# A change to a kernel

A Trainium2 kernel in raw Bass. Each change is traced through the code before it is run; then its result is given, and at the end why.

## The inputs

From the reference program:

~~~python
kernel_name = 'mk_adj_preln_d1_adj_r2_78daf7'
_drawn_inputs = setup_inputs
def setup_inputs(seed: int=0):
    np.random.seed(seed)
    _w = jnp.asarray
    def _rec_inputs():
        import jax
        import jax.numpy as jnp
        _gk = jax.random.key(seed)
        x = -0.0002928 + 1 * jax.random.normal(jax.random.fold_in(_gk, 1), (4096, 256), jnp.float32)
        _a = jax.random.bernoulli(jax.random.fold_in(_gk, 2), 0.000488281, (4096, 4096))
        _a = jnp.logical_or(_a, jnp.swapaxes(_a, -1, -2))
        _a = jnp.logical_or(_a, jnp.eye(4096, dtype=bool))
        adj = _a.astype(jnp.int32)
        return (x, adj)
    x, adj = _rec_inputs()
    def _L0_gnn_setup():
        import jax, jax.numpy as jnp
        import numpy as np
        N_X, N_NEIGH, D_IN, D_HID, D_OUT = (4096, 4096, 256, 32, 128)
        NEG_BIG = -9000000000000000.0
        key = jax.random.key(seed)
        ks = jax.random.split(key, 16)
        s_in = 1.0 / np.sqrt(D_IN)
        s_hid = 1.0 / np.sqrt(D_HID)
        return {'x': jax.random.normal(ks[0], (N_X, D_IN), jnp.float32), 'neigh': jax.random.normal(ks[1], (N_NEIGH, D_IN), jnp.float32), 'adj': jax.random.randint(ks[2], (N_X, N_NEIGH), 0, 2, jnp.int32), 'Wx1': jax.random.uniform(ks[3], (D_IN, D_HID), jnp.float32, -s_in, s_in), 'bx1': jnp.zeros((D_HID,), jnp.float32), 'Wx2': jax.random.uniform(ks[4], (D_HID, D_HID), jnp.float32, -s_hid, s_hid), 'bx2': jnp.zeros((D_HID,), jnp.float32), 'Wn1': jax.random.uniform(ks[5], (D_IN, D_HID), jnp.float32, -s_in, s_in), 'bn1': jnp.zeros((D_HID,), jnp.float32), 'Wn2': jax.random.uniform(ks[6], (D_HID, D_HID), jnp.float32, -s_hid, s_hid), 'bn2': jnp.zeros((D_HID,), jnp.float32), 'Wv': jax.random.uniform(ks[7], (D_IN, D_OUT), jnp.float32, -s_in, s_in), 'bv': jnp.zeros((D_OUT,), jnp.float32), 'Wfx': jax.random.uniform(ks[8], (D_IN, D_OUT), jnp.float32, -s_in, s_in), 'bfx': jnp.zeros((D_OUT,), jnp.float32)}
    _L0_gnn_all = _L0_gnn_setup()
    _L0_gnn_in = {k: v for k, v in _L0_gnn_all.items() if k in ('neigh', 'Wx1', 'bx1', 'Wx2', 'bx2', 'Wn1', 'bn1', 'Wn2', 'bn2', 'Wv', 'bv', 'Wfx', 'bfx')}
    del _L0_gnn_all
    return {'x': x, 'adj': adj, 'L0_gnn_neigh': _L0_gnn_in['neigh'], 'L0_gnn_Wx1': _L0_gnn_in['Wx1'], 'L0_gnn_bx1': _L0_gnn_in['bx1'], 'L0_gnn_Wx2': _L0_gnn_in['Wx2'], 'L0_gnn_bx2': _L0_gnn_in['bx2'], 'L0_gnn_Wn1': _L0_gnn_in['Wn1'], 'L0_gnn_bn1': _L0_gnn_in['bn1'], 'L0_gnn_Wn2': _L0_gnn_in['Wn2'], 'L0_gnn_bn2': _L0_gnn_in['bn2'], 'L0_gnn_Wv': _L0_gnn_in['Wv'], 'L0_gnn_bv': _L0_gnn_in['bv'], 'L0_gnn_Wfx': _L0_gnn_in['Wfx'], 'L0_gnn_bfx': _L0_gnn_in['bfx']}
def setup_inputs(seed=0):
    import zlib
    import numpy as np
    out = dict(_drawn_inputs(seed))
    spreads = {'L0_gnn_bx1': (0.0, 2.0),
     'L0_gnn_bx2': (0.0, 0.585),
     'L0_gnn_bn1': (0.0, 2.0),
     'L0_gnn_bn2': (0.0, 2.0),
     'L0_gnn_bv': (0.0, 0.1),
     'L0_gnn_bfx': (0.0, 0.1)}
    factors = {'L0_gnn_Wx1': 8.0, 'L0_gnn_Wx2': 8.0, 'L0_gnn_Wn1': 8.0, 'L0_gnn_Wn2': 8.0}
    for name, (base, spread) in spreads.items():
        noise = np.random.default_rng([zlib.crc32(name.encode()), seed]).standard_normal(out[name].shape)
        drawn = base * np.exp(spread * noise) if base else spread * noise
        out[name] = jnp.asarray(drawn.astype(out[name].dtype))
    for name, factor in factors.items():
        out[name] = (out[name] * factor).astype(out[name].dtype)
    return out
~~~

## The kernel

This version passes the check below. Parts that the changes do not touch are left out, as marked.

~~~python
from contextlib import ExitStack
import concourse.bass as bass
from concourse import mybir
FP32 = mybir.dt.float32
FP32R = mybir.dt.float32r
BF16 = mybir.dt.bfloat16
INT32 = mybir.dt.int32
ALU = mybir.AluOpType
ACT = mybir.ActivationFunctionType
AX = mybir.AxisListType
P = 128
N_X, N_NEIGH, D_IN, D_HID, D_OUT = 4096, 4096, 256, 32, 128
KT = D_IN // P
BANK = 512
GROUP = BANK
TILES = GROUP // P
GROUPS = N_X // GROUP
NEIGH_GROUPS = N_NEIGH // GROUP
CHUNK = 2 * BANK
CHUNKS = N_NEIGH // CHUNK
STEPS = GROUPS * TILES * CHUNKS
GSTEPS = TILES * CHUNKS
BLOCKS = N_NEIGH // P
EPS = 1e-5
MASKED = -float(2 ** 53)
SLOPE = 0.01
RISE = 99.0
LOAD = 2
ADJ_RING = 4
HI_RING = 3
MASK_RING = 3
DMA_RING = 1024
CONSTS_IN = 16 * 4, 16 * 3
B2_IN = 16 * 2
WIDE_IN = 16 * 2
EXP_LAG = CHUNKS + 1
HALF = 2 * CHUNK
HALVES = N_NEIGH // HALF
BACK_LAG = GSTEPS + 3
COPY_LAG = BACK_LAG + GSTEPS + 1
FIN_LAG = COPY_LAG
SUM_LAG = GSTEPS + EXP_LAG + 1
END = STEPS + FIN_LAG - GSTEPS + 2
X_LOAD, X_STATS, X_AGGR = -8, -7, -3
X_RSTD = (-3, -3, -2, -1)
X_NORM = (1, 1, 3, 3)
X_TURN = 6
X_FIRST = 8
X_TANH = 11
X_SECOND = 12
X_STACK = 13
X_WIDE, X_LEFT = 15, 18
X_LEFT_LOAD, X_SUM = 4, 9
X_RIGHT = 6
V_START, V_STRIDE = 1, 2
POOL_MASKS = BACK_LAG
WARM_UP = 12
NEWTON = 3
NEWTON_OPS = 2 + 4 * NEWTON
def build(nc, x, adj, neigh, wx1, bx1, wx2, bx2, wn1, bn1, wn2, bn2, wv, bv, wfx, bfx, out):
    with ExitStack() as ctx:
        def sb(name, shape, dt):
            return ctx.enter_context(nc.sbuf_tensor(name, shape, dt))
        def sem(name):
            return ctx.enter_context(nc.semaphore(name))
# ... lines 66 to 73 left out
        pt_lo = sb("pt_lo", [P, 2, GROUP], FP32R)
        agg = sb("agg", [P, GROUP], FP32)
        x_right = sb("x_right", [P, TILES, D_OUT], FP32)
        x_left = sb("x_left", [P, TILES * D_OUT], FP32)
        x_rows = sb("x_rows", [P, TILES, D_IN], FP32)
        x_rows_t = sb("x_rows_t", [P, KT, GROUP], FP32)
        w_fx = sb("w_fx", [P, KT, D_OUT], FP32)
        b_fx = sb("b_fx", [P, 1, D_OUT], FP32)
        ident = sb("ident", [P, P], FP32)
        b_v = sb("b_v", [P, 1, D_OUT], FP32)
        ident_bf16 = sb("ident_bf16", [P, P], BF16)
        top = sb("top", [P, 2, CHUNKS], FP32)
        neg_top = sb("neg_top", [P, 2, 1], FP32)
        sums = sb("sums", [P, 2, TILES, HALVES], FP32)
        row_sum = sb("row_sum", [P, TILES], FP32)
        inv_sum = sb("inv_sum", [P, 2, TILES], FP32)
        w1_x = sb("w1_x", [P, KT, D_HID], FP32)
        w2_x = sb("w2_x", [D_HID, P], FP32)
        b1 = sb("b1", [P, 2], FP32)
        b2 = sb("b2", [P, 2], FP32)
        stats = sb("stats", [P, TILES, 6], FP32)
        mean_var = sb("mean_var", [P, TILES, 2], FP32)
        var_eps = sb("var_eps", [P, TILES], FP32)
        factor = sb("factor", [P, TILES], FP32)
        rstd = sb("rstd", [P, TILES], FP32)
        def scratch(buffer, start, *shape):
            n = 1
            for s in shape:
                n *= s
            ap = scores[:, buffer, start:start + n]
            names = " ".join(f"d{i}" for i in range(len(shape)))
            sizes = {f"d{i}": s for i, s in enumerate(shape)}
            return ap.rearrange(f"p ({names}) -> p {names}", **sizes)
        rows = scratch(4, 0, 2, TILES, D_IN)
        hidden = scratch(4, 2048, 2, GROUP)
        w1_n = scratch(4, 3072, KT, P)
        w2_n = scratch(4, 3328, D_HID)
        x_ahead = scratch(5, 3072, TILES, D_IN)
        w_v = scratch(5, 0, KT, D_OUT)
        hidden_stack = pt_hi[:, 0:2, :]
        w2_stack = pt_lo[:, 0, 0:P]
        rows_t = scores[:, 6:8, :].rearrange("p a (g n) -> p (a g) n", n=KT * GROUP)
        ps = ctx.enter_context(nc.psum_tensor("ps_scores", [P, 2, CHUNK], FP32))
        pt = ctx.enter_context(nc.psum_tensor("ps_turned", [P, 2, BANK], FP32))
        pa = ctx.enter_context(nc.psum_tensor("ps_product", [P, 2, BANK], FP32))
        ps_hidden, ps_value = pa[:, 0, :], pt
        ps_att = [ps[:, 1, BANK:CHUNK], pa[:, 1, :]]
        consts_in, b2_in = [sem("consts_in_neigh"), sem("consts_in_x")], sem("b2_in")
        wide_in = [sem("wide_in_neigh"), sem("wide_in_x")]
        rows_in = [sem("rows_in0"), sem("rows_in1")]
        made = sem("made")
        fills = sem("fills")
        turned = sem("turned")
        turned_out = sem("turned_out")
        first_done = sem("first_done")
        hidden_done = sem("hidden_done")
        hidden_hi, hidden_lo = sem("hidden_hi"), sem("hidden_lo")
        w2_hi, w2_done = sem("w2_hi"), sem("w2_done")
        wide_done = sem("wide_done")
        second_done = sem("second_done")
        att_hi, att_out = sem("att_hi"), sem("att_out")
        v_hi_done, v_lo_done = sem("v_hi_done"), sem("v_lo_done")
        stats_done, aggr_done = sem("stats_done"), sem("aggr_done")
        joined, pool_joined = sem("joined"), sem("pool_joined")
        newton = sem("newton")
        x_rows_in, x_ahead_in = sem("x_rows_in"), sem("x_ahead_in")
        x_left_in = sem("x_left_in")
        x_summed = sem("x_summed")
        x_normed = sem("x_normed")
        x_turned, x_turned_out = sem("x_turned"), sem("x_turned_out")
        x_first, x_hidden = sem("x_first"), sem("x_hidden")
        x_second, x_att_hi, x_att = sem("x_second"), sem("x_att_hi"), sem("x_att")
        x_wide, left_done, left_out = sem("x_wide"), sem("left_done"), sem("left_out")
        adj_ready = [sem(f"adj_ready{i}") for i in range(ADJ_RING // LOAD)]
        mask_done = sem("mask_done")
        scored = sem("scored")
        risen = sem("risen")
        masked = sem("masked")
        leaked = sem("leaked")
        top_done = sem("top_done")
        exp_done = sem("exp_done")
        block_turned = sem("block_turned")
        hi_done, lo_done = sem("hi_done"), sem("lo_done")
        block_used = sem("block_used")
# ... lines 158 to 164 left out
        def wait(engine, semaphore, value):
            if value > 0:
                engine.wait_ge(semaphore, value)
        def x_due(s, stage):
            e = (s - stage) // GSTEPS + 1
            return e if (s - stage) % GSTEPS == 0 and 1 <= e < GROUPS else 0
        def x_bank(e):
            return pa[:, (e + 1) % 2, :] if e else ps[:, 1, 0:BANK]
        def value_due(s):
            v = (s - V_START) // V_STRIDE
            return v if (s - V_START) % V_STRIDE == 0 and 0 <= v < NEIGH_GROUPS else None
        def right_due(s):
            b = s - FIN_LAG - X_RIGHT
            return b // GSTEPS + 1 if b >= 0 and b % GSTEPS == 0 and b // GSTEPS < GROUPS - 1 else None
        def chunk_of(s):
            return s // GSTEPS % 2, s // CHUNKS % TILES, s % CHUNKS
        def v_halves(v, half):
            return half[:, v * TILES:(v + 1) * TILES, :].rearrange("p t d -> p (t d)")
        @block.sync
        def _(sp):
# ... lines 185 to 187 left out
            def load_neigh(e):
                par = e % 2
                sp.dma_start(rows[:, par], neigh_tiles[:, bass.ds(e * TILES, TILES), :]).then_inc(rows_in[par], 16)
            def load_x_rows(e):
                sp.dma_start(x_rows[:, :, :], x_tiles[:, bass.ds(e * TILES, TILES), :]).then_inc(x_rows_in, 16)
            def load_x_left(g):
                sp.dma_start(x_left.rearrange("p (t d) -> p t d", d=D_OUT),
                             x_tiles[:, bass.ds(g * TILES, TILES), 0:D_OUT]).then_inc(x_left_in, 16)
            def load_x_right(g):
                sp.dma_start(x_right[:, :, :],
                             x_tiles[:, bass.ds(g * TILES, TILES), D_OUT:2 * D_OUT]).then_inc(x_right_in, 16)
            load_neigh(0)
            for k in range(KT):
                sp.dma_start(w1_n[:, k].rearrange("p (r h) -> p r h", h=D_HID),
                             wn1[k * P:(k + 1) * P, :].rearrange("p (r h) -> p r h", r=1).to_broadcast(
                                 [P, P // D_HID, D_HID])).then_inc(consts_in[0], 16)
            sp.dma_start(b1[:, 0:1], bn1.rearrange("(r p a) -> r p a", r=1, a=1).to_broadcast(
                [P // D_HID, D_HID, 1])).then_inc(consts_in[0], 16)
            load_neigh(1)
            load_x_rows(0)
            sp.dma_start(w2_n, wn2.rearrange("(r p) h -> r p h", r=1).to_broadcast(
                [P // D_HID, D_HID, D_HID])).then_inc(consts_in[0], 16)
            sp.dma_start(w1_x[:, :, :], wx1.rearrange("(k p) h -> p k h", p=P)).then_inc(consts_in[1], 16)
            sp.dma_start(b1[0:D_HID, 1:2], bx1.rearrange("(p a) -> p a", a=1)).then_inc(consts_in[1], 16)
            sp.dma_start(w2_x.rearrange("p (r h) -> p r h", h=D_HID),
                         wx2.rearrange("p (a h) -> p a h", a=1).to_broadcast([D_HID, P // D_HID, D_HID])).then_inc(
                consts_in[1], 16)
            sp.dma_start(x_ahead, x_tiles[:, TILES:2 * TILES, :]).then_inc(x_ahead_in, 16)
            for side, c in enumerate((bn2, bx2)):
                sp.dma_start(b2[:, side:side + 1],
                             c.rearrange("(r p a) -> r p a", r=1, a=1).to_broadcast([P // D_HID, D_HID, 1])).then_inc(
                    b2_in, 16)
            for e in range(2, NEIGH_GROUPS):
                sp.wait_ge(turned, KT * (e - 1))
                load_neigh(e)
            for side, w, b, w_in, b_in in ((1, w_fx, b_fx, wfx, bfx), (0, w_v, b_v, wv, bv)):
                sp.dma_start(w[:, :, :], w_in.rearrange("(k p) d -> p k d", p=P)).then_inc(wide_in[side], 16)
                sp.dma_start(b[:, :, :], b_in.rearrange("(a b d) -> a b d", a=1, b=1).to_broadcast([P, 1, D_OUT])
                             ).then_inc(wide_in[side], 16)
            load_x_left(0)
            load_x_right(0)
            sp.wait_ge(x_turned, KT)
            load_x_rows(1)
            def store_left(e):
                sp.wait_ge(left_done, e + 1)
                sp.dma_start(out_tiles[:, bass.ds(e * TILES, TILES), 0:D_OUT],
                             x_left.rearrange("p (t d) -> p t d", d=D_OUT)).then_inc(left_out, 16)
            def step(s):
                if e := x_due(s, X_LOAD):
                    sp.wait_ge(x_turned, KT * e)
                    load_x_rows(e)
                if s == 3:
                    store_left(0)
                if e := x_due(s, X_LEFT):
                    store_left(e)
                if e := x_due(s, X_LEFT_LOAD):
                    sp.wait_ge(left_out, 16 * e)
                    load_x_left(e)
                if (s - FIN_LAG - 2) % GSTEPS == 0 and s >= FIN_LAG + 2:
                    g0 = (s - FIN_LAG - 2) // GSTEPS
                    g = g0
                    sp.wait_ge(right_done, g + 1)
                    sp.dma_start(out_tiles[:, bass.ds(g * TILES, TILES), D_OUT:2 * D_OUT],
                                 x_right[:, :, :]).then_inc(right_out, 16)
                    if g0 < GROUPS - 1:
                        sp.wait_ge(right_out, 16 * (g + 1))
                        load_x_right(g + 1)
            for s in range(END):
                step(s)
            sp.wait_ge(right_done, GROUPS)
            sp.dma_start(out_tiles[:, (GROUPS - 1) * TILES:GROUPS * TILES, D_OUT:2 * D_OUT],
                         x_right[:, :, :]).then_inc(right_out, 16)
            sp.wait_ge(left_out, 16 * GROUPS)
            sp.wait_ge(right_out, 16 * GROUPS)
        @block.gpsimd
        def _(pool):
            pool.memset(ident[:, :], 0.0).then_inc(fills, 1)
            pool.memset(ident_bf16[:, :], 0.0).then_inc(fills, 1)
            pool.wait_ge(fills, 2)
            pool.affine_select(out=ident[:, :], in_=ident[:, :], compare_op=ALU.not_equal, fill=1.0,
                               base=0, pattern=[[-1, P]], channel_multiplier=1).then_inc(made, 1)
            pool.affine_select(out=ident_bf16[:, :], in_=ident_bf16[:, :], compare_op=ALU.not_equal, fill=1.0,
                               base=0, pattern=[[-1, P]], channel_multiplier=1).then_inc(made, 1)
            def left_sum(e, h):
                pool.wait_ge(x_left_in, 16 * (e + 1))
                half = x_left.rearrange("p (t d) -> p t d", d=D_OUT)[:, h * TILES // 2:(h + 1) * TILES // 2]
                pool.tensor_tensor(half, half, b_fx[:, :, :].to_broadcast([P, TILES // 2, D_OUT]), ALU.add).then_inc(
                    x_summed, 1)
            def right_sum(g, h):
                pool.wait_ge(x_right_in, 16 * (g + 1))
                half = x_right[:, h * TILES // 2:(h + 1) * TILES // 2, :]
                pool.tensor_tensor(half, half, b_v[:, :, :].to_broadcast([P, TILES // 2, D_OUT]), ALU.add).then_inc(
                    right_summed, 1)
            def rstd_of(e, i):
                done = NEWTON_OPS * e
                if i == 0:
# ... lines 284 to 290 left out
                    pool.tensor_scalar(rstd.bitcast(INT32)[:, :], var_eps.bitcast(INT32)[:, :], -0.5,
                                       float(0x5f3759df), ALU.mult, ALU.add).then_inc(newton, 1)
                else:
                    done = done + 2 + 4 * (i - 1)
                    pool.wait_ge(newton, done)
# ... lines 296 to 305 left out
            def load_adj(n, tile):
                i, c = n % ADJ_RING, n % CHUNKS
                pool.dma_start(adj_in[:, i:i + LOAD, :].rearrange("p a n -> p (a n)"),
                               adj[bass.ds(tile * P, P), c * CHUNK:(c + LOAD) * CHUNK]).then_inc(
                    adj_ready[i // LOAD], 16)
# ... lines 311 to 320 left out
            def step(s):
                if POOL_MASKS <= s < STEPS:
                    parity, tile, c = chunk_of(s)
                    pool.wait_ge(risen, s + 1)
                    half = scores[:, parity * TILES + tile, c * CHUNK + BANK:(c + 1) * CHUNK]
                    pool.tensor_tensor(half, half, mask[:, s % MASK_RING, BANK:CHUNK], ALU.add).then_inc(masked, 1)
                n = s - LOAD + 2 + ADJ_RING
                if n % LOAD == 0 and ADJ_RING <= n < STEPS:
                    pool.wait_ge(mask_done, n - ADJ_RING + LOAD)
                    load_adj(n, n // CHUNKS)
                for i in range(2):
                    if e := x_due(s, X_SUM + i):
                        left_sum(e, i)
                for i in range(2):
                    if (g := right_due(s - i)) is not None:
                        right_sum(g, i)
                for i in range(NEWTON + 1):
                    if e := x_due(s, X_RSTD[i]):
                        rstd_of(e, i)
# ... lines 340 to 342 left out
        def _(act):
            def turned_copy(q):
                for k in range(KT):
                    act.wait_ge(turned, KT * q + k + 1)
                    act.activation(rows_t[:, bass.ds(q, 1), k * GROUP:(k + 1) * GROUP].rearrange("p a n -> p (a n)"),
                                   pt[:, k], ACT.Copy).then_inc(turned_out, 1)
            def neigh_step(e):
                q = e
                par = e % 2
                if e == NEIGH_GROUPS - 2:
                    x_tanh(0, x_bank(0))
                if e < NEIGH_GROUPS - 1:
                    turned_copy(q + 1)
                act.wait_ge(first_done, q + 1)
                wait(act, hidden_lo, q - 1)
                act.activation(hidden[:, par], ps_hidden, ACT.Tanh, bias=b1[:, 0:1]).then_inc(hidden_done, 1)
                act.wait_ge(hidden_done, q + 1)
                wait(act, second_done, q - 1)
                act.activation(hidden_stack[:, par], hidden[:, par], ACT.Copy).then_inc(hidden_hi, 1)
                if e == 1:
                    act.wait_ge(consts_in[1], CONSTS_IN[1])
                    for k in range(KT):
                        x_turned_copy(0, k, ps[:, 1 - k, 0:BANK])
            def x_turned_copy(e, k, bank):
                act.wait_ge(x_turned, KT * e + k + 1)
                if k == 0:
                    wait(act, x_wide, e)
                act.activation(x_rows_t[:, k, :], bank, ACT.Relu).then_inc(x_turned_out, 1)
            def x_tanh(e, bank):
                act.wait_ge(x_first, e + 1)
                wait(act, agg_turned, e - 2)
                act.activation(agg[0:D_HID, :], bank[0:D_HID, :], ACT.Tanh, bias=b1[0:D_HID, 1:2]).then_inc(x_hidden, 1)
            turned_copy(0)
            act.wait_ge(consts_in[0], CONSTS_IN[0])
            for e in range(NEIGH_GROUPS):
                neigh_step(e)
            def hi(s, u):
                b = s - BACK_LAG
                if not 0 <= b < STEPS:
                    return
                j = 2 * b + u
                act.wait_ge(block_turned, j + 1)
                if b == 0:
                    act.wait_ge(second_done, NEIGH_GROUPS)
                if 2 * b + u >= HI_RING:
                    act.wait_ge(block_used, j - HI_RING + 1)
                act.activation(pt_hi[:, (2 * b + u) % HI_RING], pt[:, u], ACT.Copy).then_inc(hi_done, 1)
            def aggregate(s):
                b = s - COPY_LAG
                if b >= 0 and b % GSTEPS == 0 and b // GSTEPS < GROUPS:
                    g = b // GSTEPS
                    act.wait_ge(block_used, (g + 1) * BLOCKS)
                    wait(act, agg_turned, g)
                    act.wait_ge(x_second, min(GROUPS, g + 3))
                    act.activation(agg[:, :], pa[:, g % 2], ACT.Copy).then_inc(agg_out, 1)
            def rise(s):
                if s >= STEPS:
                    return
                parity, tile, c = chunk_of(s)
                act.wait_ge(scored, s + 1)
                if s == GSTEPS:
                    act.wait_ge(second_done, NEIGH_GROUPS)
                if s == GSTEPS + CHUNKS:
                    act.wait_ge(v_lo_done, NEIGH_GROUPS)
                if tile == 0 and s >= 2 * GSTEPS:
                    act.wait_ge(block_turned, (s // GSTEPS - 2) * BLOCKS + (c + 1) * BLOCKS // CHUNKS)
                act.activation(scores[:, parity * TILES + tile, c * CHUNK:(c + 1) * CHUNK], ps[:, s % 2],
                               ACT.Relu, scale=RISE).then_inc(risen, 1)
            def power(s):
                e = s - EXP_LAG
                if 0 <= e < STEPS and e % 2 == 0:
                    parity, tile, c = chunk_of(e)
                    if c == 0:
                        act.wait_ge(top_done, e // CHUNKS + 1)
                        if tile == 0 and e >= 2 * GSTEPS:
                            act.wait_ge(sums_done, e // GSTEPS - 1)
                    cols = scores[:, parity * TILES + tile, c * CHUNK:c * CHUNK + HALF]
                    act.activation(cols, cols, ACT.Exp, bias=neg_top[:, tile % 2, :],
                                   accum_out=sums[:, parity, tile, c // 2:c // 2 + 1]).then_inc(exp_done, 1)
            def side(s):
                if value_due(s - 1) is not None:
                    v = value_due(s - 1)
                    act.wait_ge(wide_done, v + 1)
                    act.activation(v_halves(v, v_hi), ps_value[:, v % 2], ACT.Copy).then_inc(v_hi_done, 1)
                for k in range(KT):
                    if e := x_due(s, X_TURN + k):
                        x_turned_copy(e, k, x_bank(e))
                if e := x_due(s, X_TANH):
                    x_tanh(e, x_bank(e))
            def step(s):
                hi(s, 0)
                aggregate(s)
                rise(s)
                hi(s, 1)
                power(s)
                side(s)
            for s in range(END):
                step(s)
        @block.vector
        def _(dve):
            def x_stats(e, i, rows_of_x=x_rows):
                if rows_of_x is x_rows:
                    dve.wait_ge(x_rows_in, 16 * (e + 1))
                else:
                    dve.wait_ge(x_ahead_in, 16)
                wait(dve, aggr_done, e)
                dve.bn_stats(stats[:, i, :], rows_of_x[:, i, :]).then_inc(stats_done, 1)
            def x_aggr(e):
                dve.wait_ge(stats_done, TILES * (e + 1))
                wait(dve, x_normed, TILES * e)
                wait(dve, newton, NEWTON_OPS * e)
                dve.sem_inc(joined, 1)
                for i in range(TILES):
                    last = dve.bn_aggr(mean_var[:, i, :], stats[:, i, :])
                last.then_inc(aggr_done, 1)
            def att_high(par, q):
                dve.wait_ge(second_done, q + 1)
                dve.tensor_scalar(neib[:, bass.ds(q * GROUP, GROUP)], ps_att[par], b2[:, 0:1], None,
                                  ALU.add).then_inc(att_hi, 1)
            def att_low(par, q):
                dve.wait_ge(att_hi, q + 1)
                for p in (D_HID, 3 * D_HID):
                    part = neib[p:p + D_HID, bass.ds(q * GROUP, GROUP)]
                    last = dve.scalar_tensor_tensor(part, ps_att[par][p:p + D_HID, :], b2[p:p + D_HID, 0:1],
                                                    part.bitcast(FP32), ALU.add, ALU.subtract)
                last.then_inc(att_out, 1)
            def neigh_step(e):
                q = e
                par = e % 2
                if e == 1:
                    for i in range(TILES):
                        x_normalise(0, i)
                    x_aggr(1)
                if e == NEIGH_GROUPS - 1:
                    x_stack_high(0, 0, x_bank(0))
                    x_stack_low(0, 0, x_bank(0))
                if e == NEIGH_GROUPS - 1:
                    for n in range(2):
                        mask_of(n)
                first = e == 0
                if not first:
                    att_high(1 - par, q - 1)
                dve.wait_ge(hidden_hi, q + 1)
                low = hidden_stack[P // 2:P, par]
                dve.tensor_tensor(low, hidden[P // 2:P, par], low.bitcast(FP32), ALU.subtract).then_inc(hidden_lo, 1)
                if not first:
                    att_low(1 - par, q - 1)
            def x_normalise(e, i):
                dve.wait_ge(x_rows_in, 16 * (e + 1))
                dve.wait_ge(newton, NEWTON_OPS * (e + 1))
                dve.tensor_scalar(x_rows[:, i, :], x_rows[:, i, :], mean_var[:, i, 0:1],
                                  rstd[:, i:i + 1], ALU.subtract, ALU.mult).then_inc(x_normed, 1)
            def x_stack_high(e, par, bank):
                dve.wait_ge(x_second, e + 1)
                wait(dve, scored, GSTEPS * (e - 1))
                dve.tensor_scalar(xs[:, par, :], bank, b2[:, 1:2], None, ALU.add).then_inc(x_att_hi, 1)
            def x_stack_low(e, par, bank):
                dve.wait_ge(x_att_hi, e + 1)
                low = xs[P // 2:P, par, :]
                dve.scalar_tensor_tensor(low, bank[P // 2:P, :], b2[P // 2:P, 1:2], low.bitcast(FP32),
                                         ALU.add, ALU.subtract).then_inc(x_att, 1)
            def x_left_out(e, bank):
                dve.wait_ge(x_summed, 2 * (e + 1))
                dve.wait_ge(x_wide, e + 1)
                dve.tensor_tensor(x_left[:, :], bank, x_left[:, :], ALU.add).then_inc(left_done, 1)
            def value_low(v):
                dve.wait_ge(v_hi_done, v + 1)
                dve.tensor_tensor(v_halves(v, v_lo), ps_value[:, v % 2], v_halves(v, v_hi).bitcast(FP32),
                                  ALU.subtract).then_inc(v_lo_done, 1)
            for i in range(TILES):
                x_stats(0, i)
            x_aggr(0)
            dve.wait_ge(consts_in[0], CONSTS_IN[0])
            w2_wide = w2_stack.rearrange("p (c h) -> p c h", h=D_HID)
            w2_copies = w2_n.rearrange("p (c h) -> p c h", c=1).to_broadcast([P, P // D_HID, D_HID])
            dve.tensor_copy(w2_wide, w2_copies).then_inc(w2_hi, 1)
            dve.wait_ge(w2_hi, 1)
            for p in (D_HID, 3 * D_HID):
                part = w2_wide[p:p + D_HID]
                last = dve.tensor_tensor(part, w2_copies[p:p + D_HID], part.bitcast(FP32), ALU.subtract)
            last.then_inc(w2_done, 1)
            for i in range(TILES):
                x_stats(1, i, x_ahead)
            dve.wait_ge(b2_in, B2_IN)
            def mask_of(n):
                k = n
                dve.wait_ge(adj_ready[n % ADJ_RING // LOAD], 16 * (n // ADJ_RING + 1))
                if n >= MASK_RING:
                    dve.wait_ge(scored, n - MASK_RING + 1)
                if n - MASK_RING >= POOL_MASKS:
                    dve.wait_ge(masked, n - MASK_RING + 1 - POOL_MASKS)
                dve.tensor_scalar(mask[:, n % MASK_RING, :], adj_in[:, n % ADJ_RING, :], 0.0, MASKED, ALU.is_le,
                                  ALU.mult).then_inc(mask_done, 1)
            def lo(s, u):
                b = s - BACK_LAG
                if not 0 <= b < STEPS:
                    return
                j = 2 * b + u
                dve.wait_ge(hi_done, j + 1)
                if b == 0:
                    dve.wait_ge(second_done, NEIGH_GROUPS)
                if 2 * b + u >= 2:
                    dve.wait_ge(block_used, j - 1)
                dve.tensor_tensor(pt_lo[:, u], pt[:, u], pt_hi[:, (2 * b + u) % HI_RING].bitcast(FP32),
                                  ALU.subtract).then_inc(lo_done, 1)
            def leak(s):
                n = s - 1
                if not 0 <= n < STEPS:
                    return
                parity, tile, c = chunk_of(n)
                cols = scores[:, parity * TILES + tile, c * CHUNK:(c + 1) * CHUNK]
                dve.wait_ge(risen, n + 1)
                if n >= POOL_MASKS:
                    dve.wait_ge(masked, n + 1 - POOL_MASKS)
                if c:
                    dve.wait_ge(leaked, n)
                start = top[:, tile % 2, c - 1:c] if c else -3.0e38
                if c == 0 and n >= 2 * CHUNKS:
                    dve.wait_ge(top_done, n // CHUNKS - 1)
                dve.sem_inc(joined, 1)
                dve.tensor_tensor_reduce(cols, ps[:, n % 2], cols, SLOPE, start, ALU.add, ALU.max,
                                         top[:, tile % 2, c:c + 1]).then_inc(leaked, 1)
            def negate(s):
                n = s - 1
                if not 0 <= n < STEPS or n % CHUNKS != CHUNKS - 1:
                    return
                dve.wait_ge(leaked, n + 1)
                if n >= 2 * CHUNKS:
                    dve.wait_ge(exp_done, (n // CHUNKS - 1) * HALVES)
                dve.tensor_scalar(neg_top[:, n // CHUNKS % 2, :], top[:, n // CHUNKS % 2, CHUNKS - 1:CHUNKS],
                                  -1.0, None, ALU.mult).then_inc(top_done, 1)
            def neigh_rest(s):
                if value_due(s - 2) is not None:
                    value_low(value_due(s - 2))
                if s == 1:
                    att_high(1, NEIGH_GROUPS - 1)
                    att_low(1, NEIGH_GROUPS - 1)
            def x_work(s):
                for i in range(TILES):
                    if e := x_due(s, X_STATS + i):
                        x_stats(e, i)
                    if e := x_due(s, X_NORM[i]):
                        x_normalise(e, i)
                if e := x_due(s, X_AGGR):
                    x_aggr(e)
                if e := x_due(s, X_STACK):
                    x_stack_high(e, e % 2, x_bank(e))
                if e := x_due(s, X_STACK + 1):
                    x_stack_low(e, e % 2, x_bank(e))
                if s == 1:
                    x_left_out(0, pa[:, 0, :])
                if e := x_due(s, X_LEFT):
                    x_left_out(e, x_bank(e))
            def close(s):
                b = s - SUM_LAG
                if b >= 0 and b % GSTEPS == 0 and b // GSTEPS < GROUPS:
                    g = b // GSTEPS
                    parity = g % 2
                    dve.wait_ge(exp_done, (g + 1) * TILES * HALVES)
                    if b:
                        dve.wait_ge(sums_done, g)
                    dve.reduce_sum(row_sum[:, :], sums[:, parity], axis=AX.X).then_inc(row_sum_done, 1)
                    dve.wait_ge(row_sum_done, g + 1)
                    if b:
                        dve.wait_ge(right_done, g)
                    dve.reciprocal(inv_sum[:, parity, :], row_sum[:, :]).then_inc(sums_done, 1)
                b = s - FIN_LAG
                if b >= 0 and b % GSTEPS < 2 and b // GSTEPS < GROUPS:
                    g = b // GSTEPS
                    parity = g % 2
                    if b % GSTEPS == 0:
                        dve.wait_ge(agg_turned, g + 1)
                        dve.wait_ge(sums_done, g + 1)
                        dve.wait_ge(right_summed, 2 * (g + 1))
                    for i in range(b % GSTEPS * TILES // 2, (b % GSTEPS + 1) * TILES // 2):
                        last = dve.scalar_tensor_tensor(
                            x_right[:, i, :], pa[:, parity, i * P:(i + 1) * P], inv_sum[:, parity, i:i + 1],
                            x_right[:, i, :], ALU.mult, ALU.add)
                    if b % GSTEPS == 1:
                        last.then_inc(right_done, 1)
            def step(s):
                if s < POOL_MASKS:
                    mask_of(s + 2)
                leak(s)
                lo(s, 0)
                lo(s, 1)
                if POOL_MASKS <= s < STEPS - 2:
                    mask_of(s + 2)
                neigh_rest(s)
                negate(s)
                x_work(s)
                close(s)
            for e in range(NEIGH_GROUPS):
                neigh_step(e)
            for s in range(END):
                step(s)
        @block.tensor
        def _(pe):
            def turn_rows(q, e):
                par = e % 2
                pe.wait_ge(rows_in[par], 16 * (e // 2 + 1))
                for k in range(KT):
                    wait(pe, turned_out, KT * (q - 1) + k + 1)
                    for i in range(TILES):
                        last = pe.transpose(pt[:, k, i * P:(i + 1) * P], rows[:, par, i, k * P:(k + 1) * P],
                                            ident[:, :])
                    last.then_inc(turned, 1)
            def second_layer(par, q):
                pe.wait_ge(hidden_lo, q + 1)
                wait(pe, att_out, q - 1)
                pe.matmul(ps_att[par], w2_stack, hidden_stack[:, par], start=True, stop=True).then_inc(second_done, 1)
            def neigh_step(e):
                q = e
                par = e % 2
                if e == NEIGH_GROUPS - 2:
                    for i in range(2 * KT):
                        x_first_layer(0, i, x_bank(0))
                if e < NEIGH_GROUPS - 1:
                    turn_rows(q + 1, e + 1)
                pe.wait_ge(turned_out, KT * (q + 1))
                wait(pe, hidden_done, q)
                for k in range(KT):
                    last = pe.matmul(ps_hidden, w1_n[:, k, :],
                                     rows_t[:, bass.ds(q, 1), k * GROUP:(k + 1) * GROUP].rearrange("p a n -> p (a n)"),
                                     start=k == 0, stop=k == KT - 1)
                last.then_inc(first_done, 1)
                if e == 1:
                    pe.wait_ge(w2_done, 1)
                if e > 0:
                    second_layer(1 - par, q - 1)
                if e == 1:
                    pe.wait_ge(consts_in[1], CONSTS_IN[1])
                    for k in range(KT):
                        x_turn(0, k, ps[:, 1 - k, 0:BANK])
                if e == NEIGH_GROUPS - 2:
                    for h in range(2):
                        x_second_layer(0, h, x_bank(0))
            def value_layer(v, h):
                if h == 0:
                    if v == 0:
                        pe.wait_ge(wide_in[0], WIDE_IN)
                    if v < 2:
                        pe.wait_ge(turned_out, KT * NEIGH_GROUPS)
                    else:
                        pe.wait_ge(v_lo_done, v - 1)
                for i in range(h * TILES // 2, (h + 1) * TILES // 2):
                    for k in range(KT):
                        last = pe.matmul(ps_value[:, v % 2, i * D_OUT:(i + 1) * D_OUT],
                                         rows_t[:, v, k * GROUP + i * P:k * GROUP + (i + 1) * P],
                                         w_v[:, k, :], start=k == 0, stop=k == KT - 1)
                if h == 1:
                    last.then_inc(wide_done, 1)
            def x_turn(e, k, bank):
                if k == 0:
                    wait(pe, left_done, e)
                    pe.wait_ge(x_normed, TILES * (e + 1))
                    wait(pe, right_done, e - 2)
                elif e:
                    pe.wait_ge(x_turned_out, KT * e + k)
                for i in range(TILES):
                    last = pe.transpose(bank[:, i * P:(i + 1) * P], x_rows[:, i, k * P:(k + 1) * P], ident[:, :])
                last.then_inc(x_turned, 1)
            def x_first_layer(e, i, bank):
                h, k = i // KT, i % KT
                half = slice(h * BANK // 2, (h + 1) * BANK // 2)
                pe.wait_ge(x_turned_out, KT * (e + 1))
                last = pe.matmul(bank[0:D_HID, half], w1_x[:, k, :], x_rows_t[:, k, half],
                                 start=k == 0, stop=k == KT - 1)
                if i == 2 * KT - 1:
                    last.then_inc(x_first, 1)
            def x_second_layer(e, h, bank):
                half = slice(h * BANK // 2, (h + 1) * BANK // 2)
                pe.wait_ge(x_hidden, e + 1)
                last = pe.matmul(bank[:, half], w2_x[:, :], agg[0:D_HID, half], start=True, stop=True)
                if h:
                    last.then_inc(x_second, 1)
            def x_wide_layer(e, tiles, bank):
                pe.wait_ge(x_att, e + 1)
                for i in tiles:
                    for k in range(KT):
                        last = pe.matmul(bank[:, i * D_OUT:(i + 1) * D_OUT], x_rows_t[:, k, i * P:(i + 1) * P],
                                         w_fx[:, k, :], start=k == 0, stop=k == KT - 1)
                if i == TILES - 1:
                    last.then_inc(x_wide, 1)
            pe.wait_ge(made, 2)
            for _ in range(WARM_UP):
                pe.transpose(pa[:, 1, 0:P], ident[:, :], ident[:, :])
            turn_rows(0, 0)
            pe.wait_ge(consts_in[0], CONSTS_IN[0])
            for e in range(NEIGH_GROUPS):
                neigh_step(e)
            def score(s, h):
                if s >= STEPS:
                    return
                k = s
                parity, tile, c = chunk_of(s)
                if h == 0:
                    pe.wait_ge(mask_done, k + 1)
                    if s >= 2:
                        pe.wait_ge(leaked, k - 1)
                    if s < CHUNKS:
                        pe.wait_ge(att_out, NEIGH_GROUPS - 1 if s == 1 else (s + 1) * CHUNK // GROUP)
                    if tile == 0 and c == 0:
                        pe.wait_ge(x_att, s // GSTEPS + 1)
                half = slice(h * BANK, (h + 1) * BANK)
                on_pool = h == 1 and s >= POOL_MASKS
                if not on_pool:
                    pe.matmul(ps[:, s % 2, half], ident_bf16[:, :], mask[:, s % MASK_RING, half], start=True, stop=False)
                last = pe.matmul(ps[:, s % 2, half], xs[:, parity, tile * P:(tile + 1) * P],
                                 neib[:, c * CHUNK + h * BANK:c * CHUNK + (h + 1) * BANK], start=on_pool, stop=True)
                if h == 1:
                    last.then_inc(scored, 1)
            def turn(s, u):
                b = s - BACK_LAG
                if not 0 <= b < STEPS:
                    return
                parity = b // GSTEPS % 2
                n = 2 * (b % GSTEPS) + u
                j = 2 * b + u
                per_half = BLOCKS // HALVES
                if n % per_half == 0:
                    pe.wait_ge(exp_done, ((b // GSTEPS + 1) * TILES - 1) * HALVES + n // per_half + 1
                              )
                if b == 0 and u == 0:
                    pe.wait_ge(v_lo_done, NEIGH_GROUPS)
                if 2 * b + u >= 2:
                    pe.wait_ge(lo_done, j - 1)
                for i in range(TILES):
                    last = pe.transpose(pt[:, u, i * P:(i + 1) * P],
                                        scores[:, parity * TILES + i, n * P:(n + 1) * P], ident[:, :])
                last.then_inc(block_turned, 1)
            def product(s, u):
                b2_ = 2 * (s - BACK_LAG) + u
                if not 0 <= b2_ < 2 * STEPS:
                    return
                j = b2_
                n = b2_ % BLOCKS
                parity = b2_ // BLOCKS % 2
                pe.wait_ge(lo_done, j + 1)
                if n == 0:
                    g = b2_ // BLOCKS
                    wait(pe, right_done, g - 1)
                    pe.wait_ge(left_done, min(GROUPS, g + 2))
                acc = pa[:, parity, :]
                pe.matmul(acc, v_hi[:, n, :], pt_hi[:, b2_ % HI_RING, :], start=n == 0, stop=False)
                pe.matmul(acc, v_lo[:, n, :], pt_hi[:, b2_ % HI_RING, :], start=False, stop=False)
                pe.matmul(acc, v_hi[:, n, :], pt_lo[:, b2_ % 2, :], start=False, stop=n == BLOCKS - 1).then_inc(
                    block_used, 1)
            def agg_turn(s):
                b = s - FIN_LAG
                if b >= 0 and b % GSTEPS == 0 and b // GSTEPS < GROUPS:
                    g = b // GSTEPS
                    pe.wait_ge(agg_out, g + 1)
                    for i in range(TILES):
                        last = pe.transpose(pa[:, g % 2, i * P:(i + 1) * P], agg[:, i * P:(i + 1) * P], ident[:, :])
                    last.then_inc(agg_turned, 1)
            def side(s):
                if s == 0:
                    second_layer(1, NEIGH_GROUPS - 1)
                    pe.wait_ge(hidden_done, NEIGH_GROUPS)
                    pe.wait_ge(wide_in[1], WIDE_IN)
                    x_wide_layer(0, range(TILES), pa[:, 0, :])
                for i in range(2):
                    if e := x_due(s, X_TURN + i):
                        x_turn(e, i, x_bank(e))
                    if e := x_due(s, X_SECOND + i):
                        x_second_layer(e, i, x_bank(e))
                for i in range(2 * KT):
                    if e := x_due(s, X_FIRST + i):
                        x_first_layer(e, i, x_bank(e))
                for i in range(TILES):
                    if e := x_due(s, X_WIDE + i):
                        x_wide_layer(e, [i], x_bank(e))
                for h in range(2):
                    if value_due(s - h) is not None:
                        value_layer(value_due(s - h), h)
            def step(s):
                turn(s, 0)
                score(s, 0)
                score(s, 1)
                product(s, -2)
                turn(s, 1)
                product(s, -1)
                agg_turn(s)
                side(s)
            for s in range(END):
                step(s)
INPUTS = ["x", "adj", "L0_gnn_neigh", "L0_gnn_Wx1", "L0_gnn_bx1", "L0_gnn_Wx2", "L0_gnn_bx2", "L0_gnn_Wn1",
          "L0_gnn_bn1", "L0_gnn_Wn2", "L0_gnn_bn2", "L0_gnn_Wv", "L0_gnn_bv", "L0_gnn_Wfx", "L0_gnn_bfx"]
def kernel(**inputs):
    import numpy as np
    import concourse.bacc as bacc
    from concourse.bass_utils import run_bass_kernel_spmd
    nc = bacc.Bacc("TRN2", target_bir_lowering=False, num_devices=1, dynamic_dma_scratch_size=DMA_RING)
    arrays, args = {}, []
    for name in INPUTS:
        a = np.ascontiguousarray(inputs[name])
        arrays[f"in_{name}"] = a
        args.append(nc.dram_tensor(f"in_{name}", a.shape, mybir.dt.from_np(a.dtype), kind="ExternalInput").ap())
    out = nc.dram_tensor("out_h", (N_X, 2 * D_OUT), FP32, kind="ExternalOutput").ap()
# ... lines 843 to 845 left out
~~~

## The check

Each version is built for the chip and then run in the instruction-level simulator with its race detector on. The run must end, and the outputs must be finite and agree with the reference within bounds. A version can fail by a data race, a semaphore race, a deadlock, NaN or inf, wrong values, a read of memory that it has not written, or a refusal by the build. The simulator fills memory that was never written with NaN and refuses most reads of bytes that still belong to an earlier tile.

## Change 1, to the kernel above

~~~diff
--- before.py
+++ after.py
@@ -30,7 +30,7 @@
 HI_RING = 3
 MASK_RING = 3
 DMA_RING = 1024
-CONSTS_IN = 16 * 4, 16 * 3
+CONSTS_IN = 16 * 4, 16 * 6
 B2_IN = 16 * 2
 WIDE_IN = 16 * 2
 EXP_LAG = CHUNKS + 1
@@ -88,7 +88,7 @@
         row_sum = sb("row_sum", [P, TILES], FP32)
         inv_sum = sb("inv_sum", [P, 2, TILES], FP32)
         w1_x = sb("w1_x", [P, KT, D_HID], FP32)
-        w2_x = sb("w2_x", [D_HID, P], FP32)
+        w2_x = sb("w2_x", [P, 2, P], FP32)
         b1 = sb("b1", [P, 2], FP32)
         b2 = sb("b2", [P, 2], FP32)
         stats = sb("stats", [P, TILES, 6], FP32)
@@ -122,7 +122,7 @@
         wide_in = [sem("wide_in_neigh"), sem("wide_in_x")]
         rows_in = [sem("rows_in0"), sem("rows_in1")]
         made = sem("made")
-        fills = sem("fills")
+        fills, cleared = sem("fills"), sem("cleared")
         turned = sem("turned")
         turned_out = sem("turned_out")
         first_done = sem("first_done")
@@ -208,10 +208,13 @@
             sp.dma_start(w2_n, wn2.rearrange("(r p) h -> r p h", r=1).to_broadcast(
                 [P // D_HID, D_HID, D_HID])).then_inc(consts_in[0], 16)
             sp.dma_start(w1_x[:, :, :], wx1.rearrange("(k p) h -> p k h", p=P)).then_inc(consts_in[1], 16)
-            sp.dma_start(b1[0:D_HID, 1:2], bx1.rearrange("(p a) -> p a", a=1)).then_inc(consts_in[1], 16)
-            sp.dma_start(w2_x.rearrange("p (r h) -> p r h", h=D_HID),
-                         wx2.rearrange("p (a h) -> p a h", a=1).to_broadcast([D_HID, P // D_HID, D_HID])).then_inc(
-                consts_in[1], 16)
+            sp.dma_start(b1[:, 1:2], bx1.rearrange("(r p a) -> r p a", r=1, a=1).to_broadcast(
+                [P // D_HID, D_HID, 1])).then_inc(consts_in[1], 16)
+            sp.wait_ge(cleared, 1)
+            for j in range(TILES):
+                sp.dma_start(w2_x[j * D_HID:(j + 1) * D_HID, j % 2, :].rearrange("p (r h) -> p r h", h=D_HID),
+                             wx2.rearrange("p (a h) -> p a h", a=1).to_broadcast(
+                                 [D_HID, P // D_HID, D_HID])).then_inc(consts_in[1], 16)
             sp.dma_start(x_ahead, x_tiles[:, TILES:2 * TILES, :]).then_inc(x_ahead_in, 16)
             for side, c in enumerate((bn2, bx2)):
                 sp.dma_start(b2[:, side:side + 1],
@@ -268,6 +271,7 @@
                                base=0, pattern=[[-1, P]], channel_multiplier=1).then_inc(made, 1)
             pool.affine_select(out=ident_bf16[:, :], in_=ident_bf16[:, :], compare_op=ALU.not_equal, fill=1.0,
                                base=0, pattern=[[-1, P]], channel_multiplier=1).then_inc(made, 1)
+            pool.memset(w2_x[:, :, :], 0.0).then_inc(cleared, 1)
             def left_sum(e, h):
                 pool.wait_ge(x_left_in, 16 * (e + 1))
                 half = x_left.rearrange("p (t d) -> p t d", d=D_OUT)[:, h * TILES // 2:(h + 1) * TILES // 2]
@@ -371,7 +375,7 @@
             def x_tanh(e, bank):
                 act.wait_ge(x_first, e + 1)
                 wait(act, agg_turned, e - 2)
-                act.activation(agg[0:D_HID, :], bank[0:D_HID, :], ACT.Tanh, bias=b1[0:D_HID, 1:2]).then_inc(x_hidden, 1)
+                act.activation(agg[:, 0:P], bank[:, 0:P], ACT.Tanh, bias=b1[:, 1:2]).then_inc(x_hidden, 1)
             turned_copy(0)
             act.wait_ge(consts_in[0], CONSTS_IN[0])
             for e in range(NEIGH_GROUPS):
@@ -430,8 +434,8 @@
                 if e := x_due(s, X_TANH):
                     x_tanh(e, x_bank(e))
             def step(s):
+                aggregate(s)
                 hi(s, 0)
-                aggregate(s)
                 rise(s)
                 hi(s, 1)
                 power(s)
@@ -625,13 +629,13 @@
                     mask_of(s + 2)
                 leak(s)
                 lo(s, 0)
+                negate(s)
+                close(s)
+                x_work(s)
                 lo(s, 1)
                 if POOL_MASKS <= s < STEPS - 2:
                     mask_of(s + 2)
                 neigh_rest(s)
-                negate(s)
-                x_work(s)
-                close(s)
             for e in range(NEIGH_GROUPS):
                 neigh_step(e)
             for s in range(END):
@@ -655,8 +659,7 @@
                 q = e
                 par = e % 2
                 if e == NEIGH_GROUPS - 2:
-                    for i in range(2 * KT):
-                        x_first_layer(0, i, x_bank(0))
+                    x_first_layer(0, x_bank(0))
                 if e < NEIGH_GROUPS - 1:
                     turn_rows(q + 1, e + 1)
                 pe.wait_ge(turned_out, KT * (q + 1))
@@ -668,6 +671,8 @@
                 last.then_inc(first_done, 1)
                 if e == 1:
                     pe.wait_ge(w2_done, 1)
+                if e == NEIGH_GROUPS - 2:
+                    x_second_layer(0, 0, x_bank(0))
                 if e > 0:
                     second_layer(1 - par, q - 1)
                 if e == 1:
@@ -675,8 +680,7 @@
                     for k in range(KT):
                         x_turn(0, k, ps[:, 1 - k, 0:BANK])
                 if e == NEIGH_GROUPS - 2:
-                    for h in range(2):
-                        x_second_layer(0, h, x_bank(0))
+                    x_second_layer(0, 1, x_bank(0))
             def value_layer(v, h):
                 if h == 0:
                     if v == 0:
@@ -702,18 +706,19 @@
                 for i in range(TILES):
                     last = pe.transpose(bank[:, i * P:(i + 1) * P], x_rows[:, i, k * P:(k + 1) * P], ident[:, :])
                 last.then_inc(x_turned, 1)
-            def x_first_layer(e, i, bank):
-                h, k = i // KT, i % KT
-                half = slice(h * BANK // 2, (h + 1) * BANK // 2)
+            def x_first_layer(e, bank):
                 pe.wait_ge(x_turned_out, KT * (e + 1))
-                last = pe.matmul(bank[0:D_HID, half], w1_x[:, k, :], x_rows_t[:, k, half],
-                                 start=k == 0, stop=k == KT - 1)
-                if i == 2 * KT - 1:
-                    last.then_inc(x_first, 1)
+                for k in range(KT):
+                    for i in range(TILES):
+                        last = pe.matmul(bank[i * D_HID:(i + 1) * D_HID, 0:P], w1_x[:, k, :],
+                                         x_rows_t[:, k, i * P:(i + 1) * P], start=k == 0, stop=k == KT - 1)
+                last.then_inc(x_first, 1)
             def x_second_layer(e, h, bank):
-                half = slice(h * BANK // 2, (h + 1) * BANK // 2)
                 pe.wait_ge(x_hidden, e + 1)
-                last = pe.matmul(bank[:, half], w2_x[:, :], agg[0:D_HID, half], start=True, stop=True)
+                rows_of = slice(h * P // 2, (h + 1) * P // 2)
+                for i in range(2):
+                    last = pe.matmul(bank[:, (2 * h + i) * P:(2 * h + i + 1) * P], w2_x[rows_of, i, :],
+                                     agg[rows_of, 0:P], start=True, stop=True)
                 if h:
                     last.then_inc(x_second, 1)
             def x_wide_layer(e, tiles, bank):
@@ -807,9 +812,8 @@
                         x_turn(e, i, x_bank(e))
                     if e := x_due(s, X_SECOND + i):
                         x_second_layer(e, i, x_bank(e))
-                for i in range(2 * KT):
-                    if e := x_due(s, X_FIRST + i):
-                        x_first_layer(e, i, x_bank(e))
+                if e := x_due(s, X_FIRST):
+                    x_first_layer(e, x_bank(e))
                 for i in range(TILES):
                     if e := x_due(s, X_WIDE + i):
                         x_wide_layer(e, [i], x_bank(e))
@@ -817,9 +821,9 @@
                     if value_due(s - h) is not None:
                         value_layer(value_due(s - h), h)
             def step(s):
-                turn(s, 0)
                 score(s, 0)
                 score(s, 1)
+                turn(s, 0)
                 product(s, -2)
                 turn(s, 1)
                 product(s, -1)
~~~

### Trace

1. Hunks in order.
- `CONSTS_IN[1]` becomes 96.
- `w2_x` becomes [128, 2, 128] FP32, 1024 bytes per partition instead of 512.
- New semaphore `cleared`.
- SP: `b1[:, 1:2]` is filled on 128 partitions; after a wait on `cleared`, four DMAs fill `w2_x`.
- Pool: a memset of `w2_x`.
- ACT: `x_tanh` works on `[:, 0:P]`; `aggregate` goes ahead of `hi(s, 0)`.
- DVE: `negate`, `close`, `x_work` now run between `lo(s, 0)` and `lo(s, 1)`.
- PE: `x_first_layer` writes four 32-partition strips, `x_second_layer` contracts over 64 rows, call sites change, and `score` goes ahead of `turn(s, 0)`.

2. Count on `consts_in[1]`: `w1_x` 16, `b1` 16, four `w2_x` loads 64, total 96 = `16 * 6`. ACT and PE both wait for it at e == 1, before `x_tanh(0)` and `x_first_layer(0, ...)` at e == 6. The count is exact.

3. Can the memset race the loads or block them? Pool's memset follows only waits on its own `fills`. `sp.wait_ge(cleared, 1)` stands before the four DMAs, so no cycle through SP arises. The zero parts reach PE through `cleared`, SP and `consts_in[1]`. The four DMAs have disjoint destinations.

4. Contents of `w2_x`: j=0 fills rows 0-31 slot 0; j=1 rows 32-63 slot 1; j=2 rows 64-95 slot 0; j=3 rows 96-127 slot 1; the rest is 0. Source and destination are both [32, 4, 32]. The `b1` load has the shape of the `bn1` load and a separate column.

5. First layer. For each i the output is `bank[32i:32i+32, 0:128]`, with lhsT [128, 32] and rhs [128, 128]. Does `start` of one strip clear another's sums? The Trainium skill's PSUM page limits the clearing to the bank × quadrants written; each strip is its own quadrant, so k=0 starts and k=1 adds correctly. Its TensorE page allows output starts at 0/32/64/96. Different column tiles may share a bank. All 128 partitions of columns 0:128 are written before `x_first`.

6. `x_tanh` writes `agg[:, 0:P]`: partition 32i+h, column n holds hidden h of row i*128+n. Second layer h=0, i=0: rows 0-63, slot 0 gives tile 0 since rows 32-63 have zero weights, and `agg` there is finite. i=1, slot 1 gives tile 1. h=1 gives tiles 2 and 3 in columns 256:512. Values are right, with every `agg` row read having been written.

7. Row tiles: h=0 uses array rows 0-63 and h=1 rows 64-127, both into one bank on all quadrants. The PSUM page warns that different row tiles of one tiling mode must not write one bank together. For e=0 the calls are separated by `second_layer(1, 5)`, a full K=128 matmul. For e>=1, h=0 is in `side` at 16(e-1)+12 and h=1 one step later, with full-height `score` matmuls between. Within one h both matmuls share the same rows. Matmuls complete in program order, and the full-array one occupies both halves, which keeps the pairs apart.

8. `agg` reuse. `x_tanh(e)` waits `agg_turned` e-2. For e=3 that is step 43 against `agg_turn` of g=0 at 36. `aggregate(g)` waits `x_second` g+3: g=0 needs e=2, done at step 29. The last, g=7, is capped at 8. `x_second` sits on the last matmul, after both readers. Closed in both directions.

9. For e=0: PE at neigh step 6 issues `x_first_layer`, later waits `x_hidden` 1. ACT's `x_tanh(0)` opens its neigh step 6 and needs only that `x_first`; its step 5 needs PE step 5. `second_layer(1, 5)` needs `hidden_lo` 6 from step 5. The moved wait is met.

10. ACT order. GSTEPS=16, BACK_LAG=19, COPY_LAG=36. `aggregate(36)` waits `block_used` 32, given by `product(35, -1)`, which needs `lo_done` 32 from DVE step 34. `turn(35, 0)` needs `exp_done` 15, which is e=28 at ACT step 33. Nothing needs `hi(36, 0)`. For g=7, step 148 repeats this with 256 blocks from step 147.

11. PE order. `score(s)` waits `leaked` s-1 (DVE step s-1) and `mask_done` s+1 (DVE step s-2). DVE step s-1's `leak` is first and depends on `lo` of step s-2, fed by `turn` of s-2. ACT's `hi(s, 0)` waits for `turn(s, 0)`, now behind `score(s)`, but `score(s)` asks nothing of ACT step s. `score` writes `ps`, `turn` writes `pt`, so the swap removes no bank protection. At s=0, `x_att` 1 and `att_out` 2 still guard it.

12. DVE order, `close`. At step 36 it waits `agg_turned` 1 before `lo(36, 1)` and `mask_of(38)`. Does PE need either to reach `agg_turn(36)`? `score(36)` needs `mask_done` 37 (step 34) and `leaked` 35. `turn(36, 0)` and `turn(36, 1)` need `lo_done` 33 and 34, both from step 35. `product(36, -1)` needs `lo_done` 34, and its group's `left_done` 3 came at step 34. The ACT copy needs none of them. `agg_turn` waits only on `agg_out`. At 148 the same chain holds. No cycle.

13. DVE `x_work`. At 29, `x_stack_high(2, ...)` waits `x_second` 3 from PE `side(29)`; PE gets there with `lo_done` 20 from step 28. At 34, `x_left_out(2)` waits PE `side(34)`, likewise. ACT's `hi(s, 1)` needs `block_used` from `product(s, -2)`, not `lo(s, 1)`. `normalise` keeps its `newton` wait; `rstd_of` is partly left out and unchanged.

14. At s=1, `x_left_out(0)` now precedes `att_high(1, 7)`. It waits `x_wide` 1 from PE `side(0)`, where `second_layer(1, 7)` waits only `hidden_lo` 8 and `att_out` 6. `score(1)` wants `att_out` 7, `score(3)` wants 8, supplied later in DVE step 1. `value_low(v)` at 2v+3 still precedes `value_layer(v+2)` at 2v+5.

15. Does `negate` ahead of `close` expose a same-engine read? `negate` waits `leaked`; `close` waits `row_sum_done` and `sums_done`; `x_stack_low` waits `x_att_hi`, `x_aggr` waits `stats_done`. The moved calls exchange no bytes without a wait.

16. Space: growth is 512 bytes per partition; the declarations of the large buffers are left out, so no total can be formed.

17. Forecast: no fault was followed to a failure. The riskiest new access is the pair of row-half writes into one bank, closed by the intervening full matmul (`second_layer` or `score`). The early DVE wait on `agg_turned` is closed by `lo_done` 34 being reached at step 35. A pass is expected.

Verdict before the run: it passes the check (chance of passing: 86 in 100).

### Result

The version failed with a data race.

~~~text
PsumBankConflict: PSUM bank conflict (core 0): PE WRITE(ps_scores) and the earlier PE WRITE(ps_scores) both use PSUM bank 2, partitions 0-31, and nothing orders them: the earlier instruction is PE instruction #113 and engine PE is only synchronized with PE instructions through #101. PSUM collision: two Tensor Engine matmuls from different row tiles (stationary operands at SBUF partitions 0 and 64, tiling mode 64x128) write the same PSUM bank quadrant (partitions 0-127 and 0-127) without ordering. The PE array runs different row tiles of one tiling mode concurrently; on trn2 this is NRT error 1004 (PSUM_COLLISION) at 4 or more fp32 columns per matmul and silently wrong sums at 1-2 columns.
Prior Instruction I-4827 :  PE Matmult out=[dt.float32@ps_scores_set+1152:[[2048, 128], [1, 128]]] in=[dt.float32@agg_set:[[512, 64], [1, 128]], dt.float32@w2_x_set+128:[[256, 64], [1, 128]]] start_tensor_calc=True stop_tensor_calc=True tile_size=(64, 128) tile_position=(0, 0) 
Current Instruction I-4832 :  PE Matmult wait:S[x_hidden]>=1 out=[dt.float32@ps_scores_set+1280:[[2048, 128], [1, 128]]] in=[dt.float32@agg_set+32768:[[512, 64], [1, 128]], dt.float32@w2_x_set+16384:[[256, 64], [1, 128]]] start_tensor_calc=True stop_tensor_calc=True tile_size=(64, 128) tile_position=(64, 0) 
~~~

## Trying a fix

Step 7 saw the hazard but dismissed it wrongly. The earlier instruction, I-4827 (PE #113), is `x_second_layer(0, 0, ...)` with i=1: rows 0-63, columns 128:256 of `ps[:, 1]`. I-4832 is `x_second_layer(0, 1, ...)` with i=0: rows 64-127, columns 256:384. Both write bank 2 on partitions 0-127. The change's `rows_of` put the halves on different row tiles; `second_layer(1, 5)` between them orders nothing for the check. The wait for `x_hidden` 1 precedes both halves, and PE is synchronized only through #101. Half 1 must therefore wait for half 0's completion: an increment on half 0's last matmul, counted per e, supplies it. In the shared function it covers every e, including steps 16(e-1)+12 and +13. Moving a half to another bank would break the one-bank result.

~~~diff
--- before.py
+++ after.py
@@ -144,4 +144,5 @@
         x_first, x_hidden = sem("x_first"), sem("x_hidden")
         x_second, x_att_hi, x_att = sem("x_second"), sem("x_att_hi"), sem("x_att")
+        x_half = sem("x_half")
         x_wide, left_done, left_out = sem("x_wide"), sem("left_done"), sem("left_out")
         adj_ready = [sem(f"adj_ready{i}") for i in range(ADJ_RING // LOAD)]
@@ -716,10 +717,11 @@
             def x_second_layer(e, h, bank):
                 pe.wait_ge(x_hidden, e + 1)
+                if h:
+                    pe.wait_ge(x_half, e + 1)
                 rows_of = slice(h * P // 2, (h + 1) * P // 2)
                 for i in range(2):
                     last = pe.matmul(bank[:, (2 * h + i) * P:(2 * h + i + 1) * P], w2_x[rows_of, i, :],
                                      agg[rows_of, 0:P], start=True, stop=True)
-                if h:
-                    last.then_inc(x_second, 1)
+                last.then_inc(x_second if h else x_half, 1)
             def x_wide_layer(e, tiles, bank):
                 pe.wait_ge(x_att, e + 1)
~~~

Half 0's second matmul now signals completion, and half 1 waits for count e+1 before its first write, so the two row tiles are ordered for all eight e. PE itself issued the increment earlier, so no deadlock arises, and each later increment follows the wait in program order. `x_second` keeps its counts. The cost is one more semaphore. The remaining risk is a fault in the reordered later steps, which this early stop could have hidden. Chance of passing: 88 in 100.

The patched version passed the check.

The run confirms that the wait orders the two halves for the check, with no deadlock and no fault behind the first; the patched version was not run on a chip. This cures the fault with the order that the rule for row tiles asks of software, and keeps the 64-row contraction. It gives up any overlap of half 1 with the end of half 0.

## Why change 1 failed

The deciding rule, from the Trainium skill's PSUM page, is that software must order writes by different row tiles of one tiling mode to one bank × quadrant; disjoint columns do not help. Before the change both halves read `w2_x[:, :]` and `agg[0:D_HID, half]` from partition 0, one row tile.

Such collisions are measured on trn2. Whether one would occur here, with a full-height matmul between the halves, was not run.

The trace in hindsight. Step 7 went wrong. It found the exact pair and cited the warning, then closed it: "Matmuls complete in program order, and the full-array one occupies both halves, which keeps the pairs apart." It took a K=128 matmul between the halves for the synchronization that the PSUM page leaves to software.

The printed code showed the gap. `second_layer(1, 5)` waits for `hidden_lo` 6 and `att_out` 4, and neither depends on h=0. In the failing version h=0 incremented no semaphore at all, because of `if h:` before `last.then_inc(x_second, 1)`.

Step 17 repeated the same closure for what it named the riskiest new access. Step 11 also misplaced a call: in DVE steps below `POOL_MASKS`, 19, `mask_of` comes ahead of `leak`. This had no part in the fault. The counts in steps 2 and 8 hold.

To carry over. When a matmul is split over row ranges starting at different partitions and the parts, in one tiling mode, write one PSUM bank × quadrant, look for an explicit drain between them or for a wait, at or before the second part, on a semaphore raised by the first part or by a later matmul, directly or through another engine. Program order or an intervening full-height matmul is not accepted as that ordering by the check.
